# A change to a kernel

A Trainium2 kernel in Tile. Each change is traced through the code before it is run; then its result is given, and at the end why.

## The inputs

From the reference program:

~~~python
kernel_name = 'mk_xattn_ffn_d2_seqx_r4_5add20'
~~~

The reference program's inputs, by name, type and shape:

~~~text
x: float32 [4, 512, 256]
ctx_1024: float32 [4, 512, 256]
L0_xattn_W_diff: float32 [256, 256]
L0_xattn_b_diff: float32 [256]
L0_xattn_ln_g: float32 [256]
L0_xattn_ln_b: float32 [256]
L0_xattn_W1: float32 [1024, 256]
L0_xattn_b1: float32 [1024]
L0_xattn_W2: float32 [256, 1024]
L0_xattn_b2: float32 [256]
L0_ffn_W_in: float32 [256, 256]
L0_ffn_b_in: float32 [256]
L0_ffn_W_gate: float32 [256, 8]
L0_ffn_b_gate: float32 [8]
L0_ffn_W1: float32 [8, 256, 1024]
L0_ffn_b1: float32 [8, 1024]
L0_ffn_W2: float32 [8, 1024, 256]
L0_ffn_b2: float32 [8, 256]
L0_ffn_W_out: float32 [256, 256]
L0_ffn_b_out: float32 [256]
L1_xattn_Wq: float32 [256, 256]
L1_xattn_bq: float32 [256]
L1_xattn_Wk: float32 [256, 256]
L1_xattn_bk: float32 [256]
L1_xattn_Wv: float32 [256, 256]
L1_xattn_bv: float32 [256]
L1_xattn_Wo: float32 [256, 256]
L1_xattn_bo: float32 [256]
L1_ffn_w_red: float32 [256, 16]
L1_ffn_wg: float32 [8, 16]
L1_ffn_W1: float32 [8, 256, 512]
L1_ffn_b1: float32 [8, 512]
L1_ffn_W2: float32 [8, 512, 256]
L1_ffn_b2: float32 [8, 256]
~~~

## The kernel

This version passes the check below. Parts that the changes do not touch are left out, as marked.

~~~python
from contextlib import ExitStack
from itertools import chain
import numpy as np
import concourse.bacc as bacc
import concourse.bass as bass
import concourse.tile as tile
from concourse import mybir
from concourse._compat import with_exitstack
from concourse.bass import ts
from concourse.bass_utils import run_bass_kernel_spmd
from concourse.masks import make_identity
F32 = mybir.dt.float32
AF = mybir.ActivationFunctionType
ALU = mybir.AluOpType
AX = mybir.AxisListType
I32 = mybir.dt.int32
B, S, D = 4, 512, 256
P = 128
NT = S // P
NC = D // P
HD = 1024
NE = 8
H1 = 512
HEADS, DH = 16, 16
NG = 4
RED = 16
LN_EPS = 1e-5
P_EPS = 1e-8
N = B * S
CAP = N
ROW = D + 1
TT = 256
TILES0 = (2 * N + NE * (TT - 1)) // TT
TILES1 = (N + NE * (TT - 1)) // TT
NOWHERE = 1 << 20
@with_exitstack
def xattn_ffn_kernel(ctx: ExitStack, tc: tile.TileContext, a: dict, out: bass.AP):
    nc = tc.nc
    const = ctx.enter_context(tc.tile_pool(name="const", bufs=1))
    wpool = ctx.enter_context(tc.tile_pool(name="weights", bufs=2))
    small = ctx.enter_context(tc.tile_pool(name="small", bufs=3))
    xtp = ctx.enter_context(tc.tile_pool(name="xnT", bufs=2))
    psT = ctx.enter_context(tc.tile_pool(name="psT", bufs=2, space=bass.MemoryType.PSUM))
    fp0 = ctx.enter_context(tc.tile_pool(name="f0", bufs=1))
    layer0 = ExitStack()
    cpool = layer0.enter_context(tc.tile_pool(name="context", bufs=1))
    xs, cs = [], []
    def load_batch(b):
        xb = const.tile([P, NT, D], F32, tag=f"x{b}", name=f"x{b}")
        cb = cpool.tile([P, NT, D + 2], F32, tag=f"c{b}", name=f"c{b}")
        nc.sync.dma_start(xb, a["x"][b].rearrange("(p t) d -> p t d", t=NT))
        nc.sync.dma_start(cb[:, :, 0:D], a["ctx_1024"][b].rearrange("(p t) d -> p t d", t=NT))
        nc.gpsimd.memset(cb[:, :, D : D + 2], 1.0)
        xs.append(xb)
        cs.append(cb)
    load_batch(0)
    ident = const.tile([P, P], F32, tag="ident", name="ident")
    make_identity(nc, ident)
    halved = const.tile([P, NT], F32, tag="halved", name="halved")
    nc.gpsimd.memset(halved, -0.5)
    falling = const.tile([P, NT, NE], F32, tag="falling", name="falling")
    for e in range(NE):
        nc.gpsimd.memset(falling[:, :, e : e + 1], float(NE - e))
    def rows(name, n=D):
        w = const.tile([P, NC, n], F32, tag=name, name=name)
        nc.sync.dma_start(w, a[name].rearrange("(c p) n -> p c n", p=P))
        return w
    def columns(name):
        w = const.tile(list(a[name].shape), F32, tag=name, name=name)
        nc.sync.dma_start(w, a[name])
        return w
    def spread_row(name, n=D):
        w = const.tile([P, n], F32, tag=name, name=name)
        nc.sync.dma_start(w, a[name].partition_broadcast(P))
        return w
    def packed(name):
        padded = wpool.tile([P, NC, HEADS, 32], F32, tag="w1", name=f"{name}_in")
        w = const.tile([P, NC, HEADS, DH], F32, tag=name, name=name)
        nc.sync.dma_start(padded, a[name].rearrange("(c p) (h r) -> p c h r", p=P, r=32))
        for c in range(NC):
            nc.gpsimd.tensor_copy(w[:, c, :, :], padded[:, c, :, 1 : 1 + DH])
        return w.rearrange("p c h d -> p c (h d)")
    def packed_column(name):
        w = const.tile([P, NC], F32, tag=name, name=name)
        for hd in range(HEADS):
            c, r = divmod(hd * DH, P)
            g, j = divmod(hd, 4)
            nc.sync.dma_start(w[r : r + DH, c : c + 1], a[name][32 * j + 1 : 32 * j + 1 + DH, g : g + 1])
        return w
    def load_w1(ap, n):
        w = wpool.tile([P, NC, n], F32, tag="w1", name="w1")
        nc.sync.dma_start(w, ap.rearrange("(c p) n -> p c n", p=P))
        return w
    def load_w2(ap, n):
        w = wpool.tile([P, n // P, D], F32, tag="w2", name="w2")
        nc.sync.dma_start(w, ap.rearrange("(k p) n -> p k n", p=P))
        return w
    wk, wv = packed("Wk_pad"), rows("L1_xattn_Wv")
    bk, bv = packed_column("bk_pad"), spread_row("L1_xattn_bv")
    load_batch(1)
    wdT = rows("WdT")
    b_diff = spread_row("L0_xattn_b_diff")
    ln_g_col, ln_b_col = columns("ln_g_col"), columns("ln_b_col")
    w1_mlp, b1_mlp = load_w1(a["W1T"], HD), columns("b1_mlp_col")
    b2_mlp, w2_mlp = spread_row("L0_xattn_b2"), load_w2(a["W2T"], HD)
    ln_g, ln_b = spread_row("L0_xattn_ln_g"), spread_row("L0_xattn_ln_b")
    w_in = const.tile([P, NC, D + NE], F32, tag="w_in", name="w_in")
    nc.sync.dma_start(w_in[:, :, 0:D], a["L0_ffn_W_in"].rearrange("(c p) n -> p c n", p=P))
    w_gate, b_in = rows("L0_ffn_W_gate", NE), columns("b_in_col")
    b_gate = spread_row("L0_ffn_b_gate", NE)
    load_batch(2)
    load_batch(3)
    def load_later():
        w_out, b_out = rows("L0_ffn_W_out"), spread_row("L0_ffn_b_out")
        wq, bo = packed("Wq_pad"), spread_row("L1_xattn_bo")
        bq = packed_column("bq_pad")
        wo = const.tile([P, NC, D], F32, tag="wo", name="wo")
        for hd in range(HEADS):
            c, r = divmod(hd * DH, P)
            nc.sync.dma_start(wo[r : r + DH, c, :], a["Wo_pad"][32 * hd + 1 : 32 * hd + 1 + DH, :])
        w_red, wg = rows("L1_ffn_w_red", RED), columns("L1_ffn_wg")
        return w_out, b_out, wq, bo, bq, wo, w_red, wg
    before = const.tile([P, P], F32, tag="before", name="before")
    nc.gpsimd.memset(before, 1.0)
    nc.gpsimd.affine_select(
        before, before, pattern=[[1, P]], compare_op=ALU.is_gt, fill=0.0, base=0, channel_multiplier=-1
    )
    ones = const.tile([P, P], F32, tag="ones", name="ones")
    nc.gpsimd.memset(ones, 1.0)
    region = const.tile([P, NT, NE], F32, tag="region", name="region")
    full = const.tile([P, NE, CAP // TT], F32, tag="full", name="full")
    number = const.tile([P, TILES0, NE], F32, tag="number", name="number")
    for e in range(NE):
        nc.gpsimd.memset(region[:, :, e : e + 1], float(e * CAP))
    for j in range(CAP // TT):
        nc.gpsimd.memset(full[:, :, j : j + 1], float(j * TT))
    for i in range(TILES0):
        nc.gpsimd.memset(number[:, i, :], float(i))
    nowhere = const.tile([P, ROW], F32, tag="nowhere", name="nowhere")
    nc.gpsimd.memset(nowhere[:, 0:D], 0.0)
    nc.gpsimd.iota(
        nowhere[:, D:ROW].bitcast(I32), pattern=[[0, 1]], base=NOWHERE, channel_multiplier=0
    )
    sent = [tc.dram_tile([(NE + 1) * CAP, ROW], F32, name=f"sent{layer}") for layer in range(2)]
    came = [tc.dram_tile([picks * N, D], F32, name=f"came{layer}") for layer, picks in enumerate((2, 1))]
    PIECES = 16
    def clear(layer):
        n = (NE + 1) * CAP // PIECES
        for i in range(PIECES):
            piece = nc.sync.dma_start(
                sent[layer][i * n : (i + 1) * n, :].rearrange("(p r) w -> p r w", p=P),
                nowhere.unsqueeze(1).to_broadcast([P, n // P, ROW]),
            )
            tc.keep_in_program_order(piece)
            yield
    keys = [tc.dram_tile([D, S], F32, name=f"keys{b}") for b in range(B)]
    values = [tc.dram_tile([P, NT * D], F32, name=f"values{b}") for b in range(B)]
    def pad(n):
        for _ in range(n):
            yield
    def over(v, n):
        return v.unsqueeze(2).to_broadcast([P, v.shape[1], n])
    def per_token(v, n=NT):
        return v.unsqueeze(1).to_broadcast([P, n, v.shape[1]])
    def normalize(dst, src, engine=None, tts=range(NT)):
        stats = small.tile([P, NT, nc.vector.BN_STATS_DIM], F32, tag="stats", name="stats")
        mv = small.tile([P, NT, nc.vector.BN_AGGR_DIM], F32, tag="mv", name="mv")
        var = small.tile([P, NT], F32, tag="var", name="var")
        rstd = small.tile([P, NT], F32, tag="rstd", name="rstd")
        these = slice(tts[0], tts[-1] + 1)
        for t in tts:
            nc.vector.bn_stats(stats[:, t, :], src[:, t, 0:D])
            nc.vector.bn_aggr(mv[:, t, :], stats[:, t, :])
        nc.vector.tensor_scalar(var[:, these], mv[:, these, 1], LN_EPS, None, ALU.add)
        nc.gpsimd.tensor_tensor(rstd[:, these], var[:, these], halved[:, these], ALU.pow)
        for t in tts:
            (engine or nc.vector).tensor_scalar(
                dst[:, t, 0:D], src[:, t, 0:D], mv[:, t, 0:1], rstd[:, t : t + 1], ALU.subtract, ALU.mult
            )
    def transposed(dst, src, finish=None):
        for c in range(NC):
            ps = psT.tile([P, S], F32, tag="psT", name="psTr")
            for t in range(NT):
                nc.tensor.transpose(ps[:, ts(t, P)], src[:, t, ts(c, P)], ident)
            if finish is not None:
                finish(dst[:, c, :], ps, c)
            elif c % 2:
                nc.scalar.copy(dst[:, c, :], ps)
            else:
                nc.vector.tensor_copy(dst[:, c, :], ps)
    def first_max(lg, ones, k):
        n = lg.shape[1]
        m = small.tile([P, n], F32, tag=f"fm_m{k}", name=f"fm_m{k}")
        key = small.tile([P, n, NE], F32, tag=f"fm_k{k}", name=f"fm_k{k}")
        top = small.tile([P, n], F32, tag=f"fm_t{k}", name=f"fm_t{k}")
        nc.vector.tensor_reduce(m, lg, AX.X, ALU.max)
        nc.vector.tensor_tensor(key, lg, over(m, NE), ALU.is_equal)
        nc.vector.tensor_tensor(key, key, falling[:, 0:n, :], ALU.mult)
        nc.vector.tensor_reduce(top, key, AX.X, ALU.max)
        nc.vector.tensor_tensor(ones[:, :, k, :], key, over(top, NE), ALU.is_equal)
        return m
    class Dispatch:
        def __init__(self, layer, pool):
            self.layer, self.pool, self.group = layer, pool, f"send{layer}"
            self.seen = pool.tile([P, NT + 1, NE], F32, tag="seen0", name="seen0")
            nc.vector.memset(self.seen[:, 0, :], 0.0)
        def rows_of(self, b, picks, pool):
            self.rows = []
            for k in range(picks):
                r = pool.tile([P, NT, ROW], F32, tag=f"rows{k}", name=f"rows{k}", bufs=1)
                nc.gpsimd.iota(
                    r[:, :, D:ROW].bitcast(I32), pattern=[[1, NT], [0, 1]], base=k * N + b * S, channel_multiplier=NT
                )
                self.rows.append(r)
            return self.rows
        def send(self, b, tts, chosen, psum, tag):
# ... lines 217 to 220 left out
            if picks == 2:
                both = small.tile([P, n, NE], F32, tag="both", name="both")
# ... lines 223 to 225 left out
            rank = psum.tile([P, n, NE], F32, tag=tag, name="rank")
            nc.tensor.matmul(rank, before, both, start=True, stop=False)
            nc.tensor.matmul(rank, ones, seen[:, these, :], start=False, stop=True)
            place = small.tile([P, n, NE], F32, tag="place", name="place")
            mine = small.tile([P, n, picks, NE], F32, tag="mine", name="mine")
            at = small.tile([P, n, picks], F32, tag="at", name="at")
            slot = pool.tile([P, n, picks], I32, tag="slot", name="slot", bufs=2)
# ... lines 233 to 248 left out
            if tts[-1] == NT - 1:
                nxt = pool.tile([P, NT + 1, NE], F32, tag=f"seen{(b + 1) % 2}", name=f"seen{b + 1}")
                nc.vector.tensor_copy(nxt[:, 0, :], seen[:, NT, :])
                self.seen = nxt
        def plan(self, psum, tag):
            pool = self.pool
            pn = psum.tile([P, NE], F32, tag=tag, name="pn")
            nc.tensor.matmul(pn, ones, self.seen[:, 0, :], start=True, stop=True)
            n = small.tile([P, NE], F32, tag="n", name="n")
            nc.vector.tensor_copy(n, pn)
            more = small.tile([P, NE, CAP // TT], F32, tag="more", name="more")
            nc.vector.tensor_tensor(more, over(n, CAP // TT), full, ALU.is_gt)
            count = small.tile([P, NE], F32, tag="count", name="count")
            nc.vector.tensor_reduce(count, more, AX.X, ALU.add)
            end = small.tile([P, NE], F32, tag="end", name="end")
            nc.vector.tensor_tensor_scan(end, ones[:, 0:NE], count, 0.0, ALU.mult, ALU.add)
            past = small.tile([P, TILES0, NE], F32, tag="past", name="past")
            e = small.tile([P, TILES0], F32, tag="e_of", name="e_of")
            first = small.tile([P, TILES0], F32, tag="first", name="first")
# ... lines 268 to 278 left out
            total = pool.tile([P, 1], I32, tag="total_i", name="total_i")
            nc.vector.tensor_copy(total, end[:, NE - 1 : NE])
            self.total = nc.values_load(total[0:1, 0:1], min_val=0, max_val=TILES0)
            self.row = pool.tile([P, TILES0], I32, tag="row_i", name="row_i")
            self.expert = pool.tile([P, TILES0], I32, tag="expert_i", name="expert_i")
            nc.vector.tensor_copy(self.row, first)
            nc.vector.tensor_copy(self.expert, e)
        def tiles(self, n_tiles, usual, n, w1_all, w2_all, b1_all, b2_all, func, tp, midp, pm_pool, po_pool, also):
            def load(i):
                e = nc.sync.value_load(self.expert[0:1, i : i + 1], min_val=0, max_val=NE - 1)
                row = nc.sync.value_load(self.row[0:1, i : i + 1], min_val=0, max_val=NE * CAP)
                rows = tp.tile([P, TT // P, ROW], F32, tag="rows", name="rows")
                nc.sync.dma_start(rows, sent[self.layer][bass.ds(row, TT), :].rearrange("(s p) w -> p s w", p=P))
                w1 = load_w1(w1_all[bass.ds(e, 1)].rearrange("o d n -> (o d) n"), n)
                w2 = load_w2(w2_all[bass.ds(e, 1)].rearrange("o k d -> (o k) d"), n)
                b1 = tp.tile([P, n // P], F32, tag="b1", name="b1")
                nc.sync.dma_start(b1, b1_all[:, bass.ds(e * (n // P), n // P)])
                b2 = tp.tile([P, D], F32, tag="b2", name="b2")
                nc.sync.dma_start(b2, b2_all[bass.ds(e, 1), :].to_broadcast([P, D]))
                return rows, w1, w2, b1, b2
            def turn(rows):
                ps = psT.tile([P, NC, TT // P, P], F32, tag="psT", name="psIn")
                for u in range(TT // P):
                    for c in range(NC):
                        nc.tensor.transpose(ps[:, c, u, :], rows[:, u, ts(c, P)], ident)
                inT = tp.tile([P, NC, TT], F32, tag="inT", name="inT")
                nc.vector.tensor_copy(inT, ps.rearrange("p c u n -> p c (u n)"))
                return inT
            def give(rows, w2, b2, mid):
                y = tp.tile([P, TT // P, D], F32, tag="y", name="y")
                def take(u, po):
                    nc.vector.tensor_tensor(y[:, u, :], po, b2, ALU.add)
                    i = nc.gpsimd.indirect_dma_start(
                        out=came[self.layer][:, :],
                        out_offset=bass.IndirectOffsetOnAxis(ap=rows[:, u, D:ROW].bitcast(I32), axis=0),
                        in_=y[:, u, :],
                        in_offset=None,
                        bounds_check=came[self.layer].shape[0] - 1,
                        oob_is_err=False,
                    )
                    tc.declare_no_dep(i.ins, group=f"take{self.layer}", reason="rows of their own")
                    tc.add_to_no_dep_group(f"take{self.layer}", i.ins)
                project(mid, w2, po_pool, take)
            def run(first, last):
                rows, w1, w2, b1, b2 = load(first)
                inT = turn(rows)
                for i in range(first, last):
                    mid = hidden(w1, n, inT, b1, func, midp, pm_pool)
                    now = rows, w2, b2, mid
                    if i + 1 < last:
                        rows, w1, w2, b1, b2 = load(i + 1)
                        inT = turn(rows)
                    give(*now)
                    next(also, None)
# ... lines 333 to 335 left out
    def hidden(w1, n, inT, bias, func, midp, psum):
        m = inT.shape[2]
        mid = midp.tile([P, n // P, m], F32, tag="mid", name="mid")
        for k in range(n // P):
            pm = psum.tile([P, m], F32, tag="pm", name="pm")
            for c in range(NC):
                nc.tensor.matmul(pm, w1[:, c, ts(k, P)], inT[:, c, :], start=c == 0, stop=c == NC - 1)
            if func == AF.Relu and k % 2:
                nc.vector.tensor_scalar(mid[:, k, :], pm, bias[:, k : k + 1], 0.0, ALU.add, ALU.max)
            else:
                nc.scalar.activation(mid[:, k, :], pm, func, bias=bias[:, k : k + 1])
        return mid
    def project(mid, w2, psum, use):
        n = mid.shape[1]
        for t in range(mid.shape[2] // P):
            po = psum.tile([P, D], F32, tag="po", name="po")
            for k in range(n):
                nc.tensor.matmul(po, mid[:, k, ts(t, P)], w2[:, k, :], start=k == 0, stop=k == n - 1)
            use(t, po)
    def probabilities(p, log, src):
        s = small.tile([P, NT], F32, tag="pr_s", name="pr_s")
        r = small.tile([P, NT], F32, tag="pr_r", name="pr_r")
# ... lines 358 to 367 left out
        yield
    def negated(dst, ps, c):
        if c % 2:
            nc.scalar.mul(dst, ps, -1.0)
        else:
            nc.vector.tensor_scalar(dst, ps, -1.0, None, ALU.mult)
    def affine(dst, ps, c):
        nc.vector.tensor_scalar(dst, ps, ln_g_col[:, c : c + 1], ln_b_col[:, c : c + 1], ALU.mult, ALU.add)
    with tc.tile_pool(name="l0a", bufs=2) as lp, tc.tile_pool(name="l0tmp", bufs=2) as tp, tc.tile_pool(
        name="l0mid", bufs=1
    ) as midp, tc.tile_pool(
        name="l0p_m", bufs=3, space=bass.MemoryType.PSUM
    ) as pm_pool, tc.tile_pool(name="l0p_o", bufs=3, space=bass.MemoryType.PSUM) as po_pool:
        qs, ps_, logs, fs = {}, {}, {}, {}
        def front(b):
            xb, cb = xs[b], cs[b]
            q = qs[b] = lp.tile([P, NT, D], F32, tag="q", name=f"q{b}")
            qp = ps_[b] = tp.tile([P, NT, D], F32, tag="qp", name="qp")
            ql = logs[b] = tp.tile([P, NT, D], F32, tag="ql", name="ql")
            kp = tp.tile([P, NT, D], F32, tag="kp", name="kp", bufs=1)
            kl = tp.tile([P, NT, D], F32, tag="kl", name="kl", bufs=1)
            normalize(q, xb)
            yield
            of_q, of_k = probabilities(qp, ql, q), probabilities(kp, kl, cb[:, :, 0:D])
            for _ in of_k:
                next(of_q)
                yield
            nc.vector.tensor_tensor(qp, qp, kp, ALU.subtract)
            nc.gpsimd.tensor_tensor(q, q, per_token(b_diff), ALU.add)
            yield
            nc.vector.tensor_tensor(ql, ql, kl, ALU.subtract)
            yield
        def attend(b):
            cb, q = cs[b], qs[b]
            dT = xtp.tile([P, NC, S], F32, tag="xnT", name="dT")
            lT = lp.tile([P, NC, S], F32, tag="lT", name="lT")
            transposed(dT, ps_[b])
            yield
            transposed(lT, logs[b])
            yield
            es = lp.tile([P, NT, S], F32, tag="es", name="es", bufs=1)
            for m in range(NT):
                pm = pm_pool.tile([P, S], F32, tag="pm", name="pm_sid")
                for c in range(NC):
                    nc.tensor.matmul(pm, lT[:, c, ts(m, P)], dT[:, c, :], start=c == 0, stop=c == NC - 1)
                nc.scalar.activation(es[:, m, :], pm, AF.Exp, scale=-1.0 / D**0.5)
                yield
            neg = tp.tile([P, NT, D], F32, tag="neg", name="neg", bufs=1)
            for t in range(NT):
                pf = po_pool.tile([P, D + 2], F32, tag="po", name="pf")
                for m in range(NT):
                    nc.tensor.matmul(pf, es[:, m, ts(t, P)], cb[:, m, :], start=m == 0, stop=m == NT - 1)
                rs = small.tile([P, 1], F32, tag="rs", name="rs")
                nc.vector.reciprocal(rs, pf[:, D : D + 1])
                nc.vector.scalar_tensor_tensor(
                    neg[:, t, :], pf[:, 0:D], rs, cb[:, t, 0:D], ALU.mult, ALU.subtract
                )
                yield
            diffT = lp.tile([P, NC, S], F32, tag="lT", name="diffT")
            transposed(diffT, neg, negated)
            yield
            f = fs[b] = lp.tile([P, NT, D], F32, tag="f", name="f")
            for t in range(NT):
                pd = po_pool.tile([P, D], F32, tag="po", name="pd")
                for c in range(NC):
                    nc.tensor.matmul(pd, diffT[:, c, ts(t, P)], wdT[:, c, :], start=c == 0, stop=c == NC - 1)
                nc.vector.tensor_tensor(f[:, t, :], pd, q[:, t, :], ALU.add)
                yield
        def perceive(b):
            xb, f = xs[b], fs[b]
            h = tp.tile([P, NT, D], F32, tag="h", name="h", bufs=1)
            normalize(h, f)
            nc.gpsimd.tensor_tensor(f, f, per_token(b2_mlp), ALU.add)
            nc.gpsimd.tensor_tensor(xb, xb, per_token(ln_b), ALU.add)
            yield
            hT = xtp.tile([P, NC, S], F32, tag="xnT", name="hT")
            transposed(hT, h, affine)
            yield
            mid = midp.tile([P, HD // P, S], F32, tag="mid", name="mid")
            for k in range(HD // P):
                pm = pm_pool.tile([P, S], F32, tag="pm", name="pm")
                for c in range(NC):
                    nc.tensor.matmul(pm, w1_mlp[:, c, ts(k, P)], hT[:, c, :], start=c == 0, stop=c == NC - 1)
                nc.scalar.activation(mid[:, k, :], pm, AF.Gelu, bias=b1_mlp[:, k : k + 1])
                yield
            o = tp.tile([P, NT, D], F32, tag="h", name="o", bufs=1)
            for t in range(NT):
                po = po_pool.tile([P, D], F32, tag="po", name="po")
                for k in range(HD // P):
                    nc.tensor.matmul(
                        po, mid[:, k, ts(t, P)], w2_mlp[:, k, :], start=k == 0, stop=k == HD // P - 1
                    )
                    if k % 4 == 3:
                        yield
                nc.vector.tensor_tensor(f[:, t, :], po, f[:, t, :], ALU.add)
                if t % 2:
                    two = range(t - 1, t + 1)
                    normalize(o, f, tts=two)
                    for dst, x, y, op in (o, o, per_token(ln_g, 2), ALU.mult), (xb, xb, o, ALU.add):
                        y = y[:, t - 1 : t + 1, :] if y is o else y
                        nc.vector.tensor_tensor(dst[:, t - 1 : t + 1, :], x[:, t - 1 : t + 1, :], y, op)
                    made.add((b, t // 2))
        def gate_weights():
            ps = psT.tile([P, NC, D], F32, tag="psT", name="psW")
            for m in range(NC):
                for c in range(NC):
                    nc.tensor.transpose(ps[:, m, ts(c, P)], w_in[:, c, ts(m, P)], ident)
            turned = xtp.tile([P, NC, D], F32, tag="xnT", name="turned")
            nc.scalar.copy(turned, ps)
            b_all = xtp.tile([P, NC, P], F32, tag="xnT", name="b_all")
            nc.vector.tensor_copy(b_all, b_in.unsqueeze(2).to_broadcast([P, NC, P]))
            yield
            pg = psT.tile([P, NC, NE], F32, tag="psT", name="pw")
            for c in range(NC):
                for m in range(NC):
                    nc.tensor.matmul(
                        pg[:, c, :], turned[:, m, ts(c, P)], w_gate[:, m, :], start=m == 0, stop=m == NC - 1
                    )
            nc.vector.tensor_copy(w_in[:, :, D : D + NE], pg)
            pb = psT.tile([P, D + NE], F32, tag="psT", name="pb")
            for c in range(NC):
                nc.tensor.matmul(pb[:, ts(c, P)], b_all[:, c, :], ident, start=True, stop=True)
            for c in range(NC):
                nc.tensor.matmul(pb[:, D : D + NE], b_all[:, c, :], w_gate[:, c, :], start=c == 0, stop=c == NC - 1)
            nc.vector.tensor_copy(b_row, pb)
            nc.vector.tensor_tensor(b_row[:, D : D + NE], b_row[:, D : D + NE], b_gate, ALU.add)
            yield
        def select_weights():
            sq = small.tile([NE, RED], F32, tag="wg_sq", name="wg_sq")
            nrm = small.tile([NE, 1], F32, tag="wg_n", name="wg_n")
            nc.vector.tensor_tensor(sq, wg, wg, ALU.mult)
            nc.vector.tensor_reduce(nrm, sq, AX.X, ALU.add)
            nc.vector.tensor_scalar(nrm, nrm, 1e-8, None, ALU.max)
            nc.gpsimd.tensor_tensor(nrm, nrm, halved[0:NE, 0:1], ALU.pow)
            nc.vector.tensor_scalar(sq, wg, nrm, None, ALU.mult)
            yield
            pw = psT.tile([P, S], F32, tag="psT", name="pw")
            nc.tensor.transpose(pw[0:RED, D : D + NE], sq, ident[0:NE, 0:NE])
            for c in range(NC):
                nc.tensor.transpose(pw[0:RED, ts(c, P)], w_red[:, c, :], ident)
            turned = xtp.tile([P, NC, S], F32, tag="xnT", name="turned")
            nc.vector.tensor_copy(turned[0:RED, 0, 0 : D + NE], pw[0:RED, 0 : D + NE])
            yield
            pg = psT.tile([P, NC, NE], F32, tag="psT", name="pw")
            for c in range(NC):
                nc.tensor.matmul(
                    pg[:, c, :], turned[0:RED, 0, ts(c, P)], turned[0:RED, 0, D : D + NE], start=True, stop=True
                )
            nc.vector.tensor_copy(w_sel, pg)
            yield
        def choose(b, half):
            while (b, half) not in made:
                yield
            xb, two = xs[b], range(2 * half, 2 * half + 2)
            these = slice(2 * half, 2 * half + 2)
            if half == 0:
                xns[b] = tp.tile([P, NT, D], F32, tag="neg", name="xn", bufs=1)
                send.rows_of(b, 2, tp)
            xn, to = xns[b], list(send.rows)
            normalize(xn, xb, tts=two)
            yield
            ps = psT.tile([P, NC, 2, P], F32, tag="psT", name="psGate")
            for c in range(NC):
                for u, t in enumerate(two):
                    nc.tensor.transpose(ps[:, c, u, :], xn[:, t, ts(c, P)], ident)
            xnT = tp.tile([P, NC, 2 * P], F32, tag="gT", name="gT", bufs=1)
            nc.scalar.copy(xnT, ps.rearrange("p c u n -> p c (u n)"))
            yield
            lg = small.tile([P, 2, NE], F32, tag="lg", name="lg")
            pts = []
            for u, t in enumerate(two):
                pt = po_pool.tile([P, D + NE], F32, tag="po", name="pt")
                for c in range(NC):
                    nc.tensor.matmul(pt, xnT[:, c, ts(u, P)], w_in[:, c, :], start=c == 0, stop=c == NC - 1)
                nc.vector.tensor_tensor(lg[:, u, :], pt[:, D : D + NE], b_row[:, D : D + NE], ALU.add)
                nc.vector.tensor_tensor(to[0][:, t, 0:D], pt[:, 0:D], b_row[:, 0:D], ALU.add)
            nc.scalar.copy(to[1][:, these, 0:D], to[0][:, these, 0:D])
            yield
            chosen = small.tile([P, 2, 2, NE], F32, tag="chosen", name="chosen")
            m1 = first_max(lg, chosen, 0)
            rest = small.tile([P, 2, NE], F32, tag="rest", name="rest")
            nc.vector.scalar_tensor_tensor(rest, chosen[:, :, 0, :], -1e30, lg, ALU.mult, ALU.add)
            m2 = first_max(rest, chosen, 1)
            yield
            send.send(b, two, chosen, po_pool, "po")
            nc.gpsimd.tensor_tensor(xb[:, these, :], xb[:, these, :], per_token(b_out, 2), ALU.add)
            yield
            if half == 0:
                shares.append(fp0.tile([P, 2, NT], F32, tag=f"share{b}", name=f"share{b}"))
            share = shares[b][:, :, these]
            nc.vector.tensor_tensor(share[:, 1, :], m2, m1, ALU.subtract)
            nc.scalar.activation(share[:, 1, :], share[:, 1, :], AF.Exp)
            nc.vector.tensor_scalar(share[:, 0, :], share[:, 1, :], 1.0, None, ALU.add)
            nc.vector.reciprocal(share[:, 0, :], share[:, 0, :])
            nc.vector.tensor_tensor(share[:, 1, :], share[:, 1, :], share[:, 0, :], ALU.mult)
            yield
        def remember(b):
            cb = cs[b]
            kc = wpool.tile([P, 2, NC, S], F32, tag="w1", name="kc")
            vc = wpool.tile([P, NT, D], F32, tag="w2", name="vc")
            cT, kc = kc[:, 0, :, :], kc[:, 1, :, :]
            for c in range(NC):
                ps = psT.tile([P, S], F32, tag="psT", name="psTr1")
                for t in range(NT):
                    nc.tensor.transpose(ps[:, ts(t, P)], cb[:, t, ts(c, P)], ident)
                nc.scalar.copy(cT[:, c, :], ps)
                yield
            for m in range(NC):
                ps = psT.tile([P, S], F32, tag="psT", name="pk")
                for c in range(NC):
                    nc.tensor.matmul(ps, wk[:, c, ts(m, P)], cT[:, c, :], start=c == 0, stop=c == NC - 1)
                nc.scalar.activation(kc[:, m, :], ps, AF.Identity, bias=bk[:, m : m + 1])
                yield
            nc.sync.dma_start(keys[b].rearrange("(m p) s -> p m s", p=P), kc)
            for t in range(0, NT, 2):
                pv = psT.tile([P, 2, D], F32, tag="psT", name="pv")
                for u in range(2):
                    for c in range(NC):
                        nc.tensor.matmul(
                            pv[:, u, :], cT[:, c, ts(t + u, P)], wv[:, c, :], start=c == 0, stop=c == NC - 1
                        )
                    yield
                nc.vector.tensor_tensor(
                    vc[:, t : t + 2, :], pv, bv.unsqueeze(1).to_broadcast([P, 2, D]), ALU.add
                )
                yield
            nc.sync.dma_start(values[b], vc.rearrange("p t d -> p (t d)"))
        def together(*steps):
            steps = [x for x in steps if x is not None]
            while steps:
                steps = [x for x in steps if next(x, "end") != "end"]
        made, xns, shares = set(), {}, []
        send = Dispatch(0, fp0)
        w_sel = fp0.tile([P, NC, NE], F32, tag="w_sel", name="w_sel")
        b_row = fp0.tile([P, D + NE], F32, tag="b_row", name="b_row")
        both = lambda b: chain(choose(b, 0), choose(b, 1))
        clear0 = clear(0)
        together(front(0))
        together(remember(0))
        together(attend(0), remember(1), front(1))
        w_out, b_out, wq, bo, bq, wo, w_red, wg = load_later()
        together(gate_weights())
        together(select_weights())
        together(perceive(0), attend(1), front(2), clear0)
        together(perceive(1), both(0), attend(2), front(3))
        together(perceive(2), both(1), attend(3))
        together(perceive(3), both(2), remember(2), both(3), remember(3))
    layer0.close()
    heads = ctx.enter_context(tc.tile_pool(name="heads", bufs=1))
    kTs, vas, qTs = [], [], []
    def places(pool):
        i = len(kTs)
        kT = pool.tile([P, NG, S], F32, tag=f"kT{i}", name=f"kT{i}")
        qT = pool.tile([P, NG, S], F32, tag=f"qT{i}", name=f"qT{i}")
        va = pool.tile([P, NT, HEADS, 32], F32, tag=f"va{i}", name=f"va{i}")
# ... lines 623 to 625 left out
        for w in (kT, qT, va):
            tc.keep_in_program_order(nc.gpsimd.memset(w, 0.0))
            yield
        tc.keep_in_program_order(nc.gpsimd.memset(va[:, :, :, 0:1], 1.0))
        for r in range(4):
            tc.keep_in_program_order(nc.gpsimd.memset(kT[32 * r : 32 * r + 1, :, :], 1.0))
            yield
    def fetch(b):
        kT, va = kTs[b % 2], vas[b % 2]
        for hd in range(HEADS):
            g, r = divmod(hd, 4)
            tc.keep_in_program_order(
                nc.sync.dma_start(kT[32 * r + 1 : 32 * r + 1 + DH, g, :], keys[b][hd * DH : (hd + 1) * DH, :])
            )
            if r == 3:
                yield
        vc = heads.tile([P, NT, HEADS, DH], F32, tag="vc", name="vc1")
        tc.keep_in_program_order(nc.sync.dma_start(vc.rearrange("p t h d -> p (t h d)"), values[b]))
        yield
        for t in range(NT):
            tc.keep_in_program_order(nc.gpsimd.tensor_copy(va[:, t, :, 1 : 1 + DH], vc[:, t, :, :]))
            yield
    with tc.tile_pool(name="f0tmp", bufs=2) as tp, tc.tile_pool(
        name="f0mid", bufs=2
    ) as midp, tc.tile_pool(
        name="f0p_m", bufs=3, space=bass.MemoryType.PSUM
    ) as pm_pool, tc.tile_pool(name="f0p_o", bufs=3, space=bass.MemoryType.PSUM) as po_pool:
# ... lines 653 to 659 left out
        for b in range(B):
            y1 = tp.tile([P, NT, D], F32, tag="xn", name="y1")
            y2 = tp.tile([P, NT, D], F32, tag="tT", name="y2")
# ... lines 663 to 669 left out
            aT = xtp.tile([P, NC, S], F32, tag="xnT", name="aT")
            transposed(aT, y1)
            def add_x(t, po, xb=xs[b]):
                nc.vector.tensor_tensor(xb[:, t, :], po, xb[:, t, :], ALU.add)
            project(aT, w_out, po_pool, add_x)
    after = ExitStack()
    fp = after.enter_context(tc.tile_pool(name="f1", bufs=1))
    shares1 = []
    with tc.tile_pool(name="l1a", bufs=2) as lp, tc.tile_pool(name="l1s", bufs=1) as sp, tc.tile_pool(
        name="l1p_s", bufs=6, space=bass.MemoryType.PSUM
    ) as ps_pool:
        AHEAD = 2
# ... lines 682 to 684 left out
        send = Dispatch(1, fp)
        def flipped(dst, src, name):
            for c in range(NC):
                ps = psT.tile([P, S], F32, tag="psT", name=name)
                for t in range(NT):
                    nc.tensor.transpose(ps[:, ts(t, P)], src[:, t, ts(c, P)], ident)
                nc.scalar.copy(dst[:, c, :], ps)
                yield
        def prepare(b):
            xb = xs[b]
            xn = sp.tile([P, NT, D], F32, tag="xn", name="xn1")
            xnT = xtp.tile([P, NC, S], F32, tag="xnT", name="xnT1")
            qc = qcs[b] = sp.tile([P, NC, S], F32, tag="qc", name="qc")
# ... lines 698 to 701 left out
            for m in range(NC):
                ps = psT.tile([P, S], F32, tag="psT", name="pq")
# ... lines 704 to 720 left out
        def scores(kind, i, t, head):
            b, g = divmod(i, NG)
            r = slice(32 * head, 32 * head + 32)
            sc = ps_pool.tile([P, S], F32, tag="sc", name="scT" if kind else "sc")
            of, by = (kTs, qTs) if kind else (qTs, kTs)
            return sc, (of[b % 2][r, g, ts(t, P)], by[b % 2][r, g, :])
        def quartet(i, n):
# ... lines 728 to 738 left out
            for kind, head, sc, _ in made:
                if kind:
                    ex = exs[t, head] = lp.tile([P, S], F32, tag="ex", name="ex", bufs=10)
# ... lines 742 to 745 left out
        def put_greatest(i):
            b, g = divmod(i, NG)
            pt = psT.tile([P, S], F32, tag="psT", name="pt")
            for t in range(NT):
                nc.tensor.transpose(pt[:, ts(t, P)], nms[i % 2][:, t, :, :].rearrange("p j r -> p (j r)"), ident)
            nc.vector.tensor_tensor(qTs[b % 2][:, g, :], pt, qTs[b % 2][:, g, :], ALU.add)
        def weigh(i, t, av):
            b, g = divmod(i, NG)
            for head in range(4):
                nc.tensor.matmul(
                    av[32 * head : 32 * head + 32, :],
                    vas[b % 2][:, t, 4 * g + head, :],
                    exs.pop((t, head)),
                    start=t == 0,
                    stop=t == NT - 1,
                )
        def divide(i, avs):
            b, g = divmod(i, NG)
            if g == 0:
                ctxs[b] = lp.tile([P, NT, HEADS, DH], F32, tag="ctx", name="ctx")
            ps = psT.tile([P, NT, 4, 32], F32, tag="psT", name="psCtx")
            for t in range(NT):
                nc.tensor.transpose(ps[:, t, :, :].rearrange("p j r -> p (j r)"), avs[:, ts(t, P)], ident)
            rs = small.tile([P, NT, 4], F32, tag="rs1", name="rs1")
# ... lines 770 to 776 left out
        def finish(b):
            xb = xs[b]
            cxT = xtp.tile([P, NC, S], F32, tag="xnT", name="cxT")
            yield from flipped(cxT, ctxs[b].rearrange("p t h d -> p t (h d)"), "psTr2")
            for t in range(0, NT, 2):
                po = psT.tile([P, 2, D], F32, tag="psT", name="po1")
# ... lines 783 to 789 left out
        def choose(b):
            (to,) = send.rows_of(b, 1, fp)
            xnT = xtp.tile([P, NC, S], F32, tag="xnT", name="xnT2")
            normalize(to, xs[b], nc.gpsimd if b < B - 1 else nc.vector)
            yield from pad(2)
            yield from flipped(xnT, to, "psTr3")
            pg = psT.tile([P, NT, NE], F32, tag="psT", name="pg1")
            for t in range(NT):
                for c in range(NC):
                    nc.tensor.matmul(
                        pg[:, t, :], xnT[:, c, ts(t, P)], w_sel[:, c, :], start=c == 0, stop=c == NC - 1
                    )
            lg = small.tile([P, NT, NE], F32, tag="lg", name="lg1")
            nc.vector.tensor_copy(lg, pg)
            chosen = small.tile([P, NT, 1, NE], F32, tag="chosen", name="chosen1")
            m1 = first_max(lg, chosen, 0)
            yield from pad(2)
            send.send(b, range(NT), chosen, psT, "psT")
            score = fp.tile([P, NT], F32, tag=f"score{b}", name=f"score{b}")
            z = small.tile([P, NT, NE], F32, tag="z", name="z")
            nc.vector.tensor_tensor(z, lg, over(m1, NE), ALU.subtract)
            nc.scalar.activation(z, z, AF.Exp)
            nc.vector.tensor_reduce(score, z, AX.X, ALU.add)
            nc.vector.reciprocal(score, score)
            shares1.append(score)
            yield
        nms = []
        for i in range(2):
            nms.append(sp.tile([P, NT, 4, 32], F32, tag=f"nm{i}", name="nm"))
# ... lines 819 to 821 left out
        def step():
            while side and next(side[0], "end") == "end":
                side.pop(0)
        with tc.manual_schedule(engines={mybir.EngineType.PE}):
# ... lines 826 to 831 left out
            for i in range(-AHEAD, groups + 1):
                if (i + AHEAD) % NG == 0 and (i + AHEAD) // NG + 1 < B:
                    side.append(prepare((i + AHEAD) // NG + 1))
                for n in range(2 * NT):
# ... lines 836 to 838 left out
                    if n == 0 and i > 0:
                        weigh(i - 1, NT - 1, av)
                        avs = lp.tile([P, S], F32, tag="avs", name="avs")
                        nc.scalar.copy(avs, av)
                    elif n % 2 == 0 and n and 0 <= i < groups:
                        if t == 0:
                            av = psT.tile([P, S], F32, tag="psT", name="av")
# ... lines 846 to 860 left out
    with tc.tile_pool(name="f1tmp", bufs=2) as tp, tc.tile_pool(
        name="f1mid", bufs=2
    ) as midp, tc.tile_pool(
        name="f1p_m", bufs=3, space=bass.MemoryType.PSUM
    ) as pm_pool, tc.tile_pool(name="f1p_o", bufs=3, space=bass.MemoryType.PSUM) as po_pool:
# ... lines 866 to 871 left out
        for b in range(B):
            y1 = tp.tile([P, NT, D], F32, tag="y1", name="y1")
# ... lines 874 to 880 left out
_AS_THEY_ARE = [
# ... lines 882 to 887 left out
def _columns(v):
    return v.reshape(-1, P).T
def _head_columns(w, first=0.0):
    padded = np.zeros((w.shape[0], HEADS, 32), np.float32)
    padded[:, :, 0] = first
    padded[:, :, 1 : 1 + DH] = w.reshape(-1, HEADS, DH)
    return padded.reshape(w.shape[0], HEADS * 32)
def kernel(**inputs):
# ... lines 896 to 913 left out
    for name, v in laid.items():
        v = np.ascontiguousarray(v)
        arrays[f"in_{name}"] = v
        aps[name] = nc.dram_tensor(f"in_{name}", v.shape, mybir.dt.from_np(v.dtype), kind="ExternalInput").ap()
    out = nc.dram_tensor("out_x", (B, S, D), F32, kind="ExternalOutput").ap()
# ... lines 919 to 923 left out
~~~

## The check

Each version is built for the chip and then run in the instruction-level simulator with its race detector on. The run must end, and the outputs must be finite and agree with the reference within bounds. A version can fail by a data race, a semaphore race, a deadlock, NaN or inf, wrong values, a read of memory that it has not written, or a refusal by the build. The simulator fills memory that was never written with NaN and refuses most reads of bytes that still belong to an earlier tile. Tile gives a tile its slot at its first write; tiles of one tag take their slots in the order in which the code first writes them, while other ready work may be reordered; a deadlock over slots is found when the kernel is built.

## Change 1, to the kernel above

~~~diff
--- before.py
+++ after.py
@@ -58,9 +58,6 @@
     make_identity(nc, ident)
     halved = const.tile([P, NT], F32, tag="halved", name="halved")
     nc.gpsimd.memset(halved, -0.5)
-    falling = const.tile([P, NT, NE], F32, tag="falling", name="falling")
-    for e in range(NE):
-        nc.gpsimd.memset(falling[:, :, e : e + 1], float(NE - e))
     def rows(name, n=D):
         w = const.tile([P, NC, n], F32, tag=name, name=name)
         nc.sync.dma_start(w, a[name].rearrange("(c p) n -> p c n", p=P))
@@ -77,9 +74,10 @@
         padded = wpool.tile([P, NC, HEADS, 32], F32, tag="w1", name=f"{name}_in")
         w = const.tile([P, NC, HEADS, DH], F32, tag=name, name=name)
         nc.sync.dma_start(padded, a[name].rearrange("(c p) (h r) -> p c h r", p=P, r=32))
-        for c in range(NC):
-            nc.gpsimd.tensor_copy(w[:, c, :, :], padded[:, c, :, 1 : 1 + DH])
-        return w.rearrange("p c h d -> p c (h d)")
+        def pack():
+            for c in range(NC):
+                nc.gpsimd.tensor_copy(w[:, c, :, :], padded[:, c, :, 1 : 1 + DH])
+        return w.rearrange("p c h d -> p c (h d)"), pack
     def packed_column(name):
         w = const.tile([P, NC], F32, tag=name, name=name)
         for hd in range(HEADS):
@@ -95,7 +93,7 @@
         w = wpool.tile([P, n // P, D], F32, tag="w2", name="w2")
         nc.sync.dma_start(w, ap.rearrange("(k p) n -> p k n", p=P))
         return w
-    wk, wv = packed("Wk_pad"), rows("L1_xattn_Wv")
+    (wk, pack_wk), wv = packed("Wk_pad"), rows("L1_xattn_Wv")
     bk, bv = packed_column("bk_pad"), spread_row("L1_xattn_bv")
     load_batch(1)
     wdT = rows("WdT")
@@ -112,7 +110,8 @@
     load_batch(3)
     def load_later():
         w_out, b_out = rows("L0_ffn_W_out"), spread_row("L0_ffn_b_out")
-        wq, bo = packed("Wq_pad"), spread_row("L1_xattn_bo")
+        (wq, pack), bo = packed("Wq_pad"), spread_row("L1_xattn_bo")
+        pack()
         bq = packed_column("bq_pad")
         wo = const.tile([P, NC, D], F32, tag="wo", name="wo")
         for hd in range(HEADS):
@@ -121,26 +120,29 @@
         w_red, wg = rows("L1_ffn_w_red", RED), columns("L1_ffn_wg")
         return w_out, b_out, wq, bo, bq, wo, w_red, wg
     before = const.tile([P, P], F32, tag="before", name="before")
-    nc.gpsimd.memset(before, 1.0)
-    nc.gpsimd.affine_select(
-        before, before, pattern=[[1, P]], compare_op=ALU.is_gt, fill=0.0, base=0, channel_multiplier=-1
-    )
     ones = const.tile([P, P], F32, tag="ones", name="ones")
-    nc.gpsimd.memset(ones, 1.0)
     region = const.tile([P, NT, NE], F32, tag="region", name="region")
     full = const.tile([P, NE, CAP // TT], F32, tag="full", name="full")
     number = const.tile([P, TILES0, NE], F32, tag="number", name="number")
-    for e in range(NE):
-        nc.gpsimd.memset(region[:, :, e : e + 1], float(e * CAP))
-    for j in range(CAP // TT):
-        nc.gpsimd.memset(full[:, :, j : j + 1], float(j * TT))
-    for i in range(TILES0):
-        nc.gpsimd.memset(number[:, i, :], float(i))
+    falling = const.tile([P, NT, NE], F32, tag="falling", name="falling")
     nowhere = const.tile([P, ROW], F32, tag="nowhere", name="nowhere")
-    nc.gpsimd.memset(nowhere[:, 0:D], 0.0)
-    nc.gpsimd.iota(
-        nowhere[:, D:ROW].bitcast(I32), pattern=[[0, 1]], base=NOWHERE, channel_multiplier=0
-    )
+    def constants():
+        nc.gpsimd.memset(nowhere[:, 0:D], 0.0)
+        nc.gpsimd.iota(
+            nowhere[:, D:ROW].bitcast(I32), pattern=[[0, 1]], base=NOWHERE, channel_multiplier=0
+        )
+        nc.gpsimd.memset(before, 1.0)
+        nc.gpsimd.affine_select(
+            before, before, pattern=[[1, P]], compare_op=ALU.is_gt, fill=0.0, base=0, channel_multiplier=-1
+        )
+        nc.gpsimd.memset(ones, 1.0)
+        for e in range(NE):
+            nc.gpsimd.memset(falling[:, :, e : e + 1], float(NE - e))
+            nc.gpsimd.memset(region[:, :, e : e + 1], float(e * CAP))
+        for j in range(CAP // TT):
+            nc.gpsimd.memset(full[:, :, j : j + 1], float(j * TT))
+        for i in range(TILES0):
+            nc.gpsimd.memset(number[:, i, :], float(i))
     sent = [tc.dram_tile([(NE + 1) * CAP, ROW], F32, name=f"sent{layer}") for layer in range(2)]
     came = [tc.dram_tile([picks * N, D], F32, name=f"came{layer}") for layer, picks in enumerate((2, 1))]
     PIECES = 16
@@ -162,18 +164,18 @@
         return v.unsqueeze(2).to_broadcast([P, v.shape[1], n])
     def per_token(v, n=NT):
         return v.unsqueeze(1).to_broadcast([P, n, v.shape[1]])
-    def normalize(dst, src, engine=None, tts=range(NT)):
-        stats = small.tile([P, NT, nc.vector.BN_STATS_DIM], F32, tag="stats", name="stats")
-        mv = small.tile([P, NT, nc.vector.BN_AGGR_DIM], F32, tag="mv", name="mv")
-        var = small.tile([P, NT], F32, tag="var", name="var")
-        rstd = small.tile([P, NT], F32, tag="rstd", name="rstd")
-        these = slice(tts[0], tts[-1] + 1)
-        for t in tts:
+    def normalize(dst, src, engine=None):
+        n = src.shape[1]
+        stats = small.tile([P, n, nc.vector.BN_STATS_DIM], F32, tag="stats", name="stats")
+        mv = small.tile([P, n, nc.vector.BN_AGGR_DIM], F32, tag="mv", name="mv")
+        var = small.tile([P, n], F32, tag="var", name="var")
+        rstd = small.tile([P, n], F32, tag="rstd", name="rstd")
+        for t in range(n):
             nc.vector.bn_stats(stats[:, t, :], src[:, t, 0:D])
             nc.vector.bn_aggr(mv[:, t, :], stats[:, t, :])
-        nc.vector.tensor_scalar(var[:, these], mv[:, these, 1], LN_EPS, None, ALU.add)
-        nc.gpsimd.tensor_tensor(rstd[:, these], var[:, these], halved[:, these], ALU.pow)
-        for t in tts:
+        nc.vector.tensor_scalar(var, mv[:, :, 1], LN_EPS, None, ALU.add)
+        nc.gpsimd.tensor_tensor(rstd, var, halved[:, 0:n], ALU.pow)
+        for t in range(n):
             (engine or nc.vector).tensor_scalar(
                 dst[:, t, 0:D], src[:, t, 0:D], mv[:, t, 0:1], rstd[:, t : t + 1], ALU.subtract, ALU.mult
             )
@@ -450,7 +452,6 @@
                     nc.tensor.matmul(pm, w1_mlp[:, c, ts(k, P)], hT[:, c, :], start=c == 0, stop=c == NC - 1)
                 nc.scalar.activation(mid[:, k, :], pm, AF.Gelu, bias=b1_mlp[:, k : k + 1])
                 yield
-            o = tp.tile([P, NT, D], F32, tag="h", name="o", bufs=1)
             for t in range(NT):
                 po = po_pool.tile([P, D], F32, tag="po", name="po")
                 for k in range(HD // P):
@@ -461,11 +462,10 @@
                         yield
                 nc.vector.tensor_tensor(f[:, t, :], po, f[:, t, :], ALU.add)
                 if t % 2:
-                    two = range(t - 1, t + 1)
-                    normalize(o, f, tts=two)
-                    for dst, x, y, op in (o, o, per_token(ln_g, 2), ALU.mult), (xb, xb, o, ALU.add):
-                        y = y[:, t - 1 : t + 1, :] if y is o else y
-                        nc.vector.tensor_tensor(dst[:, t - 1 : t + 1, :], x[:, t - 1 : t + 1, :], y, op)
+                    fo, xo = f[:, t - 1 : t + 1, :], xb[:, t - 1 : t + 1, :]
+                    normalize(fo, fo)
+                    nc.vector.tensor_tensor(fo, fo, per_token(ln_g, 2), ALU.mult)
+                    nc.vector.tensor_tensor(xo, xo, fo, ALU.add)
                     made.add((b, t // 2))
         def gate_weights():
             ps = psT.tile([P, NC, D], F32, tag="psT", name="psW")
@@ -521,15 +521,15 @@
             xb, two = xs[b], range(2 * half, 2 * half + 2)
             these = slice(2 * half, 2 * half + 2)
             if half == 0:
-                xns[b] = tp.tile([P, NT, D], F32, tag="neg", name="xn", bufs=1)
                 send.rows_of(b, 2, tp)
-            xn, to = xns[b], list(send.rows)
-            normalize(xn, xb, tts=two)
+            to = list(send.rows)
+            xn = tp.tile([P, 2, D], F32, tag="xn", name="xn", bufs=1)
+            normalize(xn, xb[:, these, :])
             yield
             ps = psT.tile([P, NC, 2, P], F32, tag="psT", name="psGate")
             for c in range(NC):
-                for u, t in enumerate(two):
-                    nc.tensor.transpose(ps[:, c, u, :], xn[:, t, ts(c, P)], ident)
+                for u in range(2):
+                    nc.tensor.transpose(ps[:, c, u, :], xn[:, u, ts(c, P)], ident)
             xnT = tp.tile([P, NC, 2 * P], F32, tag="gT", name="gT", bufs=1)
             nc.scalar.copy(xnT, ps.rearrange("p c u n -> p c (u n)"))
             yield
@@ -567,20 +567,20 @@
             vc = wpool.tile([P, NT, D], F32, tag="w2", name="vc")
             cT, kc = kc[:, 0, :, :], kc[:, 1, :, :]
             for c in range(NC):
-                ps = psT.tile([P, S], F32, tag="psT", name="psTr1")
+                ps = pm_pool.tile([P, S], F32, tag="pm", name="psTr1")
                 for t in range(NT):
                     nc.tensor.transpose(ps[:, ts(t, P)], cb[:, t, ts(c, P)], ident)
                 nc.scalar.copy(cT[:, c, :], ps)
                 yield
             for m in range(NC):
-                ps = psT.tile([P, S], F32, tag="psT", name="pk")
+                ps = pm_pool.tile([P, S], F32, tag="pm", name="pk")
                 for c in range(NC):
                     nc.tensor.matmul(ps, wk[:, c, ts(m, P)], cT[:, c, :], start=c == 0, stop=c == NC - 1)
                 nc.scalar.activation(kc[:, m, :], ps, AF.Identity, bias=bk[:, m : m + 1])
                 yield
             nc.sync.dma_start(keys[b].rearrange("(m p) s -> p m s", p=P), kc)
             for t in range(0, NT, 2):
-                pv = psT.tile([P, 2, D], F32, tag="psT", name="pv")
+                pv = po_pool.tile([P, 2, D], F32, tag="po", name="pv")
                 for u in range(2):
                     for c in range(NC):
                         nc.tensor.matmul(
@@ -592,26 +592,44 @@
                 )
                 yield
             nc.sync.dma_start(values[b], vc.rearrange("p t d -> p (t d)"))
+        def part(steps, n):
+            for _ in range(n):
+                if next(steps, "end") == "end":
+                    return
+                yield
         def together(*steps):
-            steps = [x for x in steps if x is not None]
             while steps:
                 steps = [x for x in steps if next(x, "end") != "end"]
-        made, xns, shares = set(), {}, []
+        made, shares = set(), []
         send = Dispatch(0, fp0)
         w_sel = fp0.tile([P, NC, NE], F32, tag="w_sel", name="w_sel")
         b_row = fp0.tile([P, D + NE], F32, tag="b_row", name="b_row")
-        both = lambda b: chain(choose(b, 0), choose(b, 1))
         clear0 = clear(0)
-        together(front(0))
-        together(remember(0))
-        together(attend(0), remember(1), front(1))
+        fronts, attends, mlps, memory = ([g(b) for b in range(B)] for g in (front, attend, perceive, remember))
+        gates = [chain(choose(b, 0), choose(b, 1)) for b in range(B)]
+        SCORES, HIDDEN = 2 + NT, 1 + HD // P
+        next(fronts[0])
+        pack_wk()
+        together(fronts[0], part(memory[0], 2))
+        constants()
+        together(part(attends[0], SCORES), memory[0], fronts[1])
+        together(attends[0], memory[1])
+        next(mlps[0])
         w_out, b_out, wq, bo, bq, wo, w_red, wg = load_later()
-        together(gate_weights())
+        together(part(attends[1], SCORES), gate_weights(), part(clear0, 4))
         together(select_weights())
-        together(perceive(0), attend(1), front(2), clear0)
-        together(perceive(1), both(0), attend(2), front(3))
-        together(perceive(2), both(1), attend(3))
-        together(perceive(3), both(2), remember(2), both(3), remember(3))
+        for b in range(B):
+            near = lambda steps, n=1: steps[b + n : b + n + 1]
+            together(
+                part(mlps[b], HIDDEN), *near(attends), *near(fronts, 2),
+                *(part(g, 6) for g in near(gates, -1)), part(clear0, 6),
+            )
+            for g in near(mlps):
+                next(g)
+            together(
+                mlps[b], *(part(g, SCORES) for g in near(attends, 2)), *near(gates, -1), part(clear0, 6),
+                *(memory[2:3] if b == 2 else ()), *((gates[3], chain(pad(8), memory[3])) if b == 3 else ()),
+            )
     layer0.close()
     heads = ctx.enter_context(tc.tile_pool(name="heads", bufs=1))
     kTs, vas, qTs = [], [], []
~~~

### Trace

1. Hunks in order.
- `falling`: its memsets move into `constants()`.
- `packed`: the copies out of `padded` (tag `w1`, `wpool`, bufs=2) become the closure `pack`; `pack_wk` is deferred, the `wq` pack is called at once.
- `constants()`: writes `nowhere`, `before`, `ones`, `falling`, `region`, `full`, `number`.
- `normalize`: tiles sized by `n = src.shape[1]`.
- `perceive`: tile `o` (tag `h`) is dropped; normalisation is in place on `f`.
- `choose`: `xn` leaves tag `neg` for a new tag `xn`, [P,2,D], bufs=1.
- `remember`: PSUM moves from `psT` to `pm` and `po` (bufs=3 each).
- Schedule: `part()`, `SCORES`=6, `HIDDEN`=9, two `together` calls per batch.

2. Do the two `w1` slots suffice? First writes: `Wk_pad_in`, then `w1_mlp` (held to perceive(3)), then kc0. `pack_wk()` precedes `part(memory[0], 2)`, so kc0 waits only on an earlier-written copy. kc1 is written in `together(attends[0], memory[1])`, after memory[0] has ended. `Wq_pad_in` follows the end of memory[1]. kc2 comes in the second call of b=2, kc3 in that of b=3. `Wq_pad_in` and kc3 each follow their predecessor's `keys` DMA; kc2 follows the `pack()` copies out of `Wq_pad_in`. For `w2`, `w2_mlp` plus one `vc` at a time behaves alike.

3. Are the constants written before use? `constants()` runs before the first `clear0` step and all gates. `Dispatch.__init__` only memsets `seen`. `clear0` has 16 pieces: 4, then 6 (b=0 first call), then 6 (b=0 second call). All are written before gates[0] starts at b=1.

4. Shapes. `normalize(fo, fo)`: statistics are read from both rows before the `tensor_scalar` overwrites them, and the overlap is exact with identical addresses. `f` rows t-1, t have no later reader but the add into `xo`. `pv` [P,2,256] fp32 is 2048 bytes, one bank; PSUM stays at 2+3+3 = 8 banks. `xn` adds 2 KiB per partition; the total cannot be formed.

5. Step counts. attend: 2 transposes, 4 scores (6 = `SCORES`), 4 `pf`, diffT, 4 `pd`: 15 yields. perceive: normalise, hT, 8 hidden, 8 projection yields, then a tail. `next(mlps[b])` takes step 1, `part(…, 9)` takes steps 2 to 10, and the second call does the projection. `made (b,0)` appears in projection round 5, `(b,1)` in round 9. choose has 6 yields per half, so `part(g, 6)` is half 0. `probabilities` is partly left out, so front's count is not known.

6. Dictionary order. `fronts[b+2]` ends in the first call of b; `attends[b+2]` begins in its second call. `attends[b+1]` ends in the first call, then `next(mlps[b+1])` reads `fs[b+1]`. No lookup precedes its entry.

7. Single-slot tags. `es`: es(b+2) is written in the second call of b, after the `pf` reads of es(b+1) in the first. es1 follows the end of attends[0]. `h`: h(b+1) follows `transposed(hT, h, affine)` of b. `mid`: mid(b+1) follows projection b. `neg` is written and consumed inside one attend. `kp`/`kl` are released by front's subtractions.

8. Two-slot tags.
- `q`: q2 is written in round 1 of b=0's first call; q0 ended with attends[0], q1 is live. q3 at b=1: q1 is gone, q2 live.
- `f`: f(b+1) is written while f(b) is live, and f(b-1) ended in the earlier second call.
- `lT`: lT0, diffT0, lT1, diffT1 alternate, each done before the next but one.
- `xnT`: in `together(part(attends[1]…), gate_weights()…)` round 1 writes dT1, `turned`, `b_all`, three tiles in two slots. `b_all` (vector copy) needs dT1 or `turned` released. `turned` is read by the `pg` matmuls of round 2, which do not need `b_all`; dT1 is read by scores in rounds 3 to 6.

9. Does `b_all` close a cycle? The printed semantics give a slot at first write and allow other ready work to be reordered. The `pg` matmuls need `turned`, `w_gate` and a `psT` slot. `psT` order: two for dT1, psW, two for lT1 (round 2; `attends[1]` comes first), `pg`, `pb`. The lT1 tiles drain by `nc.vector.tensor_copy` (c=0) and `nc.scalar.copy` (c=1) into tag `lT`, which has a free slot. Those copies are ready work independent of `b_all`, so the scheduler can place them before it. Then `pg` is written, `turned` is released, `b_all` gets that slot, and `pb` follows. The next `xnT` tile is `select_weights`' `turned`, after dT1's scores. The cycle opens through `pg`, and reordering on VectorE is enough for it.

10. `po` pressure at b=3, second call. Order per round: mlps[3], gates[2] half 1 (6 steps), gates[3], memory[3] after `pad(8)`. `po` of t spans 2 yields; `pt` is consumed within its step. `pv` spans 3 rounds but starts near round 13, after the projection. At b=2, memory[2] starts `pv` in round 5 beside one projection `po`, and `rank` of gates[1] in round 5: three tiles, each released by its own consumers. `send` is partly left out.

11. Is gates[3] kept apart from gates[2] half 1? `made (3,0)` is added in round 5 by mlps[3], which runs first. In round 5 gates[2] executes its step 5, `send.send(2, two, …)`, and then gates[3] executes `send.rows_of(3, 2, tp)`. So the `rows` iota (bufs=1) follows batch 2's last send in program order, `self.rows` is replaced only after it, and `self.seen = nxt` is set before batch 3 sends. The margin is zero rounds, yet the order holds. In round 6 gates[2] fills `shares[2]`, appended at b=3's first call.

12. `small` tags (bufs=3) across yields. `m1`, `m2` of gates[2] live through rounds 4 to 6; gates[3] writes `fm_m0` in round 8. `xn` of gates[2] half 1 is consumed in round 2, before round 5. choose(3,0) spans rounds 5 to 10; choose(3,1) starts in round 11, after `(3,1)`.

13. Does `xb` see the right order? `xb += ln_b` comes in perceive step 1, after front's `normalize(q, xb)`. choose reads only halves in `made`, and adds `b_out` after its normalise. `shares` append in order 0 to 3. `b_row` and `w_in[:, :, D:]` are written by `gate_weights` (2 yields, run fully) before any gate.

14. PE neighbours in the moved PSUM tiles. Each `pm` or `po` tile owns a bank while live; the groups in `pv[:, u, :]` run u=0 to its stop before u=1 starts. The Trainium skill, "PSUM — Partial Sum Buffer", says a start clears the bank's bits and not its data, so finished u=0 sums survive.

15. Weighing. No unwritten read or value fault follows from the printed lines. The riskiest places are `b_all` as third `xnT` tile, freed by the `pg` matmuls that release `turned`, and the `rows_of(3…)` iota, closed by gates[2] standing before gates[3] in `together`. A slot deadlock at build is the main residual risk, SBUF space the second. A pass is forecast.

Verdict before the run: it passes the check (chance of passing: 66 in 100).

### Result

The version passed the check.

## Why change 1 passed

A near version deadlocked:

~~~text
DeadlockException: Deadlock detected!
Tile rows0_1474 (needed by I-1475, InstIota from kernel.py::213) is waiting for a slot of tag 'rows0' (without tag= or offset=, a tile's tag is its name) of pool 'l0tmp' (bufs=1); all of that tag's slots are held by rows0_1032.
Tile rows1_1476 (needed by I-1477, InstIota from kernel.py::213) is waiting for a slot of tag 'rows1' (without tag= or offset=, a tile's tag is its name) of pool 'l0tmp' (bufs=1); all of that tag's slots are held by rows1_1034.
Tile xn_1031 (needed by I-1046, InstTensorScalarPtr from kernel.py::179) is waiting for a slot of tag 'neg' of pool 'l0tmp' (bufs=1); all of that tag's slots are held by neg_999.
[cut]
~~~

From that version to this one (the hunks that bear on the fault; 3 others are left out):

~~~diff
--- before.py
+++ after.py
@@ -523,13 +522,13 @@
             these = slice(2 * half, 2 * half + 2)
             if half == 0:
-                xns[b] = tp.tile([P, NT, D], F32, tag="neg", name="xn", bufs=1)
                 send.rows_of(b, 2, tp)
-            xn, to = xns[b], list(send.rows)
-            normalize(xn, xb, tts=two)
+            to = list(send.rows)
+            xn = tp.tile([P, 2, D], F32, tag="xn", name="xn", bufs=1)
+            normalize(xn, xb[:, these, :])
             yield
             ps = psT.tile([P, NC, 2, P], F32, tag="psT", name="psGate")
             for c in range(NC):
-                for u, t in enumerate(two):
-                    nc.tensor.transpose(ps[:, c, u, :], xn[:, t, ts(c, P)], ident)
+                for u in range(2):
+                    nc.tensor.transpose(ps[:, c, u, :], xn[:, u, ts(c, P)], ident)
             xnT = tp.tile([P, NC, 2 * P], F32, tag="gT", name="gT", bufs=1)
             nc.scalar.copy(xnT, ps.rearrange("p c u n -> p c (u n)"))
~~~

The weak place is the one-slot tag `neg`. In the first `together` of the trips b=1 and b=2, round 1 has `attends[b+1]` write `neg[:, 0, :]`, then `gates[b-1]` normalise into `xn`. The line that holds is `xn = tp.tile([P, 2, D], F32, tag="xn", name="xn", bufs=1)`: `xn` has its own slot, freed one round later by the `psGate` transposes.

In the near version `xn` had `tag="neg"`, and the message shows `xn_1031` waiting on `neg_999`. The checker's rule decides it: tiles of one tag are first written in code order, and a slot is freed after its last reader. `neg` is last read by `transposed(diffT, neg, negated)` in round 5. Its `psT` tiles come after `psGate` of round 2, which reads `xn`. So `xn` waits for `neg`, `neg` for `psGate`, and `psGate` for `xn`. The message is cut, so this closing edge is likely, not shown. The `rows0` and `rows1` waits are likely downstream: those slots are freed by `send`, which needs `xn`.

The kernel before the change also had `xn` on `neg`. There `both(b)` first wrote `xn` six rounds before `attend` first wrote `neg`, its second half came just ahead of that write in the same round, and `psGate` needed nothing from `neg`.

The chip: not run.

The trace in hindsight. The forecast was right. Step 4 leaves out one reader: the `ln_g` multiply also reads the `f` rows, in place, before the add into `xo`. Steps 7 to 12, the slot walk, carried it, but they missed the line that mattered most. Step 1 lists `xn` leaving `neg`, step 7 closes `neg` within one attend, and step 12 checks `xn` only against other gates; none ties the new tag to round 1, where `neg` and `xn` are both written. Step 15 ranked `b_all` and `rows_of` as riskiest instead. The pass settles the `b_all` doubt of step 9, the SBUF space left open in step 4, and the `po` count of step 10. Step 5 left `front`'s count open because `probabilities` is partly left out, which step 6 does not need, and steps 10 and 11 rested on `send`, also partly left out.

To carry over. When a change re-interleaves generators, list for each bufs=1 tag shared by two of them which tile is written first, then check whether that tile's last reader needs a tile of another tag that the code writes after the waiting tile's readers.
